# A change to a kernel

A Trainium2 kernel in raw Bass. Each change is traced through the code before it is run; then its result is given, and at the end why.

## The inputs

The reference program's inputs, by name, type and shape:

~~~text
x: float32 [1024, 128]
src: int32 [32768]
dst: int32 [32768]
edge_attr_64: float32 [32768, 64]
L0_gnn_mW1: float32 [320, 256]
L0_gnn_mb1: float32 [256]
L0_gnn_mW2: float32 [256, 256]
L0_gnn_mb2: float32 [256]
L0_gnn_mW3: float32 [256, 128]
L0_gnn_mb3: float32 [128]
L0_gnn_uW1: float32 [384, 256]
L0_gnn_ub1: float32 [256]
L0_gnn_uW2: float32 [256, 256]
L0_gnn_ub2: float32 [256]
L0_gnn_uW3: float32 [256, 128]
L0_gnn_ub3: float32 [128]
L1_gnn_W: float32 [128, 128]
L1_gnn_b: float32 [128]
~~~

## The kernel

This version passes the check below. Parts that the changes do not touch are left out, as marked.

~~~python
from contextlib import ExitStack
import concourse.bass as bass
from concourse import mybir
P = 128
ALU = mybir.AluOpType
ACT = mybir.ActivationFunctionType
F32 = mybir.dt.float32
F32R = mybir.dt.float32r
BF16 = mybir.dt.bfloat16
F16 = mybir.dt.float16
I32 = mybir.dt.int32
AX_X = mybir.AxisListType.X
LN_EPS = 1e-5
def gnn_preln_kernel(nc, x, src_cols, dst_cols, edge_attr_t, mW1, mb1, mW2, mb2_cols, mW3, mb3,
                     uW1, ub1_cols, uW2, ub2_cols, uW3, ub3, gcn_W, gcn_b, out):
    N, D = x.shape
    TILES = src_cols.shape[1]
    ED = edge_attr_t.shape[0]
    H = mW2.shape[0]
    NC = N // P
    KH = H // P
    GT = 4
    GE = GT * P
    GROUPS = TILES // GT
    HB = 512
    NH = N // HB
    HC = NC // NH
    halves_by_m = [(n, m) for n in range(NH) for m in range(KH)]
    RING = 4
    AT = 3
    PAIR_ATT = 32
    assert D == P and 2 * ED == P and H == 2 * P and GROUPS % 2 == 0
    table_a = nc.dram_tensor("table_a", [N, H], F32).ap()
    table_b = nc.dram_tensor("table_b", [N, H], F32).ap()
    with ExitStack() as ctx:
        def sb(name, shape, dt=F32):
            return ctx.enter_context(nc.sbuf_tensor(name, shape, dt))
        def sem(name):
            return ctx.enter_context(nc.semaphore(name))
        bank = [ctx.enter_context(nc.psum_tensor(f"bank{i}", [P, HB], F32)) for i in range(8)]
        acc_bank = bank[0:2]
        z1_bank = bank[2:4]
        z1t_bank = bank[4]
        z2_bank = bank[5:7]
        msg_bank = bank[7]
        tab_bank = [bank[2], bank[3], bank[0], bank[1]]
        u1_bank = [bank[2:4], bank[4:6]]
        u2_bank = [bank[6:8], bank[0:2]]
        u3_bank = bank[2:4]
        h2t_bank = bank[4:6]
        xw_bank = bank[6:8]
        agg_bank = bank[0:2]
        x_sb = sb("x_sb", [P, NC, D])
        ends_i = sb("ends_i", [P, 2, TILES], I32)
        src_i, dst_i = ends_i[:, 0, :], ends_i[:, 1, :]
        w1_sb = sb("w1_sb", [P, 2, H])
        w1e_sb = sb("w1e_sb", [P, H])
        b1_row = sb("b1_row", [1, H])
        w2_sb = sb("w2_sb", [P, KH, H])
# ... lines 60 to 62 left out
        u1_sb = sb("u1_sb", [P, 3, H])
        ub1_sb = sb("ub1_sb", [P, KH])
        u2_sb = sb("u2_sb", [P, KH, H])
        ub2_sb = sb("ub2_sb", [P, KH])
# ... lines 67 to 71 left out
        iota_h = sb("iota_h", [P, N], F16)
        ident = sb("ident", [P, P])
        ones_bf = sb("ones_bf", [P, P], BF16)
        zeros_bf = sb("zeros_bf", [P, HB], BF16)
        ones_row = sb("ones_row", [1, P])
        ones_col = sb("ones_col", [P, 1])
# ... lines 78 to 93 left out
        tab_sb = sb("tab_sb", [P, NC, 2, H])
        uh_sb = sb("uh_sb", [P, KH, N])
        xb_sb = sb("xb_sb", [P, NC, D])
        src_f = sb("src_f", [P, TILES])
# ... lines 98 to 103 left out
        chunk_f = sb("chunk_f", [P, TILES])
        back_iota = sb("back_iota", [1, GROUPS])
        hi_f = sb("hi_f", [1, NC])
        lo_f = sb("lo_f", [1, NC])
# ... lines 108 to 110 left out
        range_i = sb("range_i", [1, NC, 4], I32)
        oh_src_c = sb("oh_src_c", [P, GT, N], BF16)
        oh_dst_c = sb("oh_dst_c", [P, RING, GT, P], BF16)
        off_dst = sb("off_dst", [P, AT, P], F16)
        c_sb = sb("c_sb", [P, 2, N])
# ... lines 116 to 172 left out
        tab_ready = sem("tab_ready")
        tab_stored = sem("tab_stored")
        uh_psum = sem("uh_psum")
        uh_ready = sem("uh_ready")
# ... lines 177 to 181 left out
        c_hot_dve = sem("c_hot_dve")
        c_hot_act = sem("c_hot_act")
        off_made = sem("off_made")
        c_used = sem("c_used")
        c_psum = sem("c_psum")
        c_ready = sem("c_ready")
        ct_psum = sem("ct_psum")
        ct_ready = sem("ct_ready")
# ... lines 190 to 230 left out
        def exists(g):
            return not isinstance(g, int) or 0 <= g < GROUPS
        def wait(engine, semaphore, value):
            if not isinstance(value, int) or value > 0:
                engine.wait_ge(semaphore, value)
        UNUSED = GT * (RING - 1)
        def visits(engine, c):
            first_visit = engine.value_load(range_i[0:1, c, 0:1], min_val=0, max_val=NC * GROUPS)
            end_visit = engine.value_load(range_i[0:1, c, 1:2], min_val=1, max_val=NC * GROUPS)
            shift = engine.value_load(range_i[0:1, c, 2:3], min_val=-NC * GROUPS, max_val=GROUPS)
            def tile0_of(visit):
                return GT * nc.s_assert_within(
                    visit + shift, 0, GROUPS - 1,
                    skip_runtime_bounds_check_because="visits of a chunk run over its range of groups")
            return first_visit, end_visit, tile0_of
        FIRST = -3
        def run_groups(engine, group, start, after=None):
            for g in range(start, 2):
                group(g, g % 2, g // 2)
                if after and g in after:
                    after[g]()
            with engine.Fori(1, GROUPS // 2 - 2) as i:
                for b in range(2):
                    group(2 * i + b, b, i)
            for g in range(GROUPS - 4, GROUPS + 1):
                group(g, g % 2, g // 2)
        @block.sync
        def _(sp):
# ... lines 259 to 281 left out
            def load_edges(g, b):
                cols = edge_attr_t[:, bass.ds(g * GE, GE)]
                sp.dma_start(e_raw[0:ED, b, :], cols).then_inc(e_loaded[b], 16)
                sp.dma_start(e_raw[ED:P, b, :], cols).then_inc(e_loaded[b], 16)
            load_edges(0, 0)
            load_edges(1, 1)
            sp.wait_ge(tab_ready, NC)
            sp.dma_start(table_a.rearrange("(c p) n -> p c n", p=P), tab_sb[:, :, 0, :]).then_inc(tab_stored, 16)
            sp.dma_start(table_b.rearrange("(c p) n -> p c n", p=P), tab_sb[:, :, 1, :]).then_inc(tab_stored, 16)
# ... lines 291 to 294 left out
            for half in range(NH):
                sp.wait_ge(out_ready, half + 1)
                c0, c1 = half * NC // NH, (half + 1) * NC // NH
                sp.dma_start(out[c0 * P:c1 * P, :].rearrange("(c p) d -> p c d", p=P),
                             o_sb[:, c0:c1, :]).then_inc(stored, 16)
            sp.wait_ge(stored, 16 * NH)
        @block.gpsimd
        def _(pool):
            steps = [0]
            def step(ins):
                steps[0] += 1
                ins.then_inc(pool_step, 1)
                pool.wait_ge(pool_step, steps[0])
            nc.gpsimd.iota(iota_f[:, :], pattern=[[1, N]], base=0, channel_multiplier=0,
                           allow_small_or_imprecise_dtypes=True).then_inc(consts_pool, 1)
            nc.gpsimd.memset(ones_bf[:, :], 1.0).then_inc(consts_pool, 1)
            nc.gpsimd.memset(zeros_bf[:, :], 0.0).then_inc(consts_pool, 1)
            nc.gpsimd.memset(ones_row[:, :], 1.0).then_inc(consts_pool, 1)
            nc.gpsimd.memset(ones_col[:, :], 1.0).then_inc(consts_pool, 1)
            nc.gpsimd.iota(back_iota[:, :], pattern=[[-1, GROUPS]], base=GROUPS, channel_multiplier=0,
                           allow_small_or_imprecise_dtypes=True).then_inc(consts_pool, 1)
            step(nc.gpsimd.memset(ident[:, :], 0.0))
            nc.gpsimd.affine_select(out=ident[:, :], in_=ident[:, :], compare_op=ALU.not_equal, fill=1.0,
# ... lines 318 to 326 left out
            def gather_src(p, s, n):
                b, q = s // 2, s % 2
                wait(pool, z1_ready, p - 3)
                copied = p + 1
                if not isinstance(p, int):
                    copied = pool.to_reg(copied)
                nc.gpsimd.tensor_copy(gidx[:, s, :, :], ends_i[:, :, bass.ds(p * 2, 2)]).then_inc(gidx_ready, 1)
# ... lines 334 to 341 left out
            def gather_dst(p, s, n):
                b, q = s // 2, s % 2
                landed = 16 * (n + 1)
                if not isinstance(p, int):
                    landed = pool.to_reg(landed)
                for t in range(2):
# ... lines 348 to 354 left out
            def gather_step(p, s, n):
                if not isinstance(p, int) or p + 1 < 2 * GROUPS:
                    gather_src(p + 1, (s + 1) % 4, n + (s + 1) // 4)
                gather_dst(p, s, n)
            gather_src(0, 0, 0)
            for s in range(4):
                gather_step(s, s, 0)
            with pool.Fori(1, GROUPS // 2 - 1) as i:
                for s in range(4):
                    gather_step(4 * i + s, s, i)
            for s in range(4):
                gather_step(2 * GROUPS - 4 + s, s, GROUPS // 2 - 1)
        @block.tensor
        def _(pe):
            pe.wait_ge(consts_pool, 7)
            for c in range(NC):
                if c % HC == 0:
                    pe.wait_ge(h_ready, c // HC + 1)
                mm = nc.tensor.transpose(bank[c // HC][:, (c % HC) * P:(c % HC + 1) * P], h_sb[:, c, :], ident[:, :])
                if c % HC == HC - 1:
                    mm.then_inc(ht_psum, 1)
            pe.wait_ge(chunks_marked, 1)
            marks = in_chunk.rearrange("p c (g t) -> p t (c g)", t=GT)
            for t in range(GT):
                mm = nc.tensor.matmul(bank[4][0:1, :], ones_bf[:, 0:1], marks[:, t, :], start=(t == 0),
                                      stop=(t == GT - 1))
            mm.then_inc(marks_psum, 1)
            pe.wait_ge(w_lo_ready, W1_SPLITS)
            for c in range(NC):
                if c == 0 or c == 3:
                    pe.wait_ge(h_lo_ready, 1 if c == 0 else 2)
                if c >= 4:
                    pe.wait_ge(tab_ready, c - 3)
                to = tab_bank[c % 4][:, :]
                part = slice(c * P, (c + 1) * P)
                nc.tensor.matmul(to, h_hi[:, part], w1_hi[:, :], start=True, stop=False, skip_group_check=True)
                nc.tensor.matmul(to, h_hi[:, part], w1_lo[:, :], start=False, stop=False, skip_group_check=True)
                nc.tensor.matmul(to, h_lo[:, part], w1_hi[:, :], start=False, stop=False, skip_group_check=True)
                nc.tensor.matmul(to[:, 0:H], one_r[:, :], b1_hi[:, :], start=False, stop=False, skip_group_check=True)
                nc.tensor.matmul(to[:, 0:H], one_r[:, :], b1_lo[:, :], start=False, stop=True,
                                 skip_group_check=True).then_inc(tab_psum, 1)
            pe.wait_ge(tab_ready, NC)
            pe.wait_ge(ranges_ready, 1)
            def turn_chunk(c):
                pe.wait_ge(c_ready, c + 1)
                wait(pe, ct_ready, c)
                for s in range(NC):
                    mm = nc.tensor.transpose(bank[6 + s // 4][:, (s % 4) * P:(s % 4 + 1) * P],
                                             c_sb[:, c % 2, s * P:(s + 1) * P], ident[:, :])
                mm.then_inc(ct_psum, 1)
            for c in range(NC):
                first_visit = pe.value_load(range_i[0:1, c, 0:1], min_val=0, max_val=NC * GROUPS)
                end_visit = pe.value_load(range_i[0:1, c, 1:2], min_val=1, max_val=NC * GROUPS)
                cb = bank[2 * (c % 2):2 * (c % 2) + 2]
                if c >= 2:
                    pe.wait_ge(c_ready, c - 1)
                for n in range(NH):
                    nc.tensor.matmul(cb[n][:, :], zeros_bf[:, 0:P], zeros_bf[:, :], start=True, stop=False,
                                     skip_group_check=True)
                with pe.Fori(first_visit, end_visit) as visit:
                    for j in range(GT):
                        if j == 0:
                            pe.wait_ge(c_hot_act, visit + 2)
                        pe.wait_ge(c_hot_dve, visit * GT + (j + 1))
                        for n in range(NH):
                            mm = nc.tensor.matmul(cb[n][:, :], oh_dst_c[:, visit % RING, j, :],
                                                  oh_src_c[:, j, n * HB:(n + 1) * HB],
                                                  start=False, stop=False, skip_group_check=True)
                        mm.then_inc(c_used, 1)
                for n in range(NH):
                    mm = nc.tensor.matmul(cb[n][:, :], zeros_bf[:, 0:P], zeros_bf[:, :], start=False, stop=True,
                                          skip_group_check=True)
                mm.then_inc(c_psum, 1)
                if c:
                    turn_chunk(c - 1)
            def update_of_node(k):
                m, n = k // NH, k % NH
                if k == 0:
                    pe.wait_ge(w_lo_ready, len(splits))
                    pe.wait_ge(c_ready, NC - 1)
                if k >= 2:
                    pe.wait_ge(uh_ready, k - 1)
                to = bank[k % 2][:, :]
                pairs = [x.rearrange("p (b a n) -> p b a n", a=2, n=PAIR_ATT)
                         for x in (to, h_hi[:, n * HB:(n + 1) * HB], h_lo[:, n * HB:(n + 1) * HB])]
                part = slice(m * P, (m + 1) * P)
                for j, (w, x) in enumerate(((u_node_hi, h_hi), (u_node_lo, h_hi), (u_node_hi, h_lo))):
                    nc.tensor.matmul(to, w[:, 0, part], x[:, n * HB:(n + 1) * HB], start=(j == 0), stop=False,
                                     skip_group_check=True)
                for w, x in ((u_node_hi, 1), (u_node_lo, 1), (u_node_hi, 2)):
                    for a in range(2):
                        mm = nc.tensor.matmul(pairs[0][:, :, a, :], w[:, 1, part], pairs[x][:, :, 1 - a, :],
                                              start=False, stop=(w is u_node_hi and x == 2), skip_group_check=True)
                mm.then_inc(uh_psum, 1)
            def first_layer(g, b, q):
                if q == 0:
                    pe.wait_ge(e_ready, g + 1)
                for t in range(2):
                    ee = e_hl[:, b, (2 * q + t) * P:(2 * q + t + 1) * P]
                    to = z1_bank[q][:, t * H:(t + 1) * H]
                    nc.tensor.matmul(to, ee, w1e_hi[:, :], start=(t == 0), stop=False, skip_group_check=True)
                    mm = nc.tensor.matmul(to, ee, w1e_lo[:, :], start=False, stop=True, skip_group_check=True)
                mm.then_inc(z1_psum, 1)
            def transpose_pair(g, q):
                wait(pe, z1_ready, 2 * g + q + 1)
                wait(pe, h1_lo_ready, 2 * g + q)
                for k in range(KH):
                    for t in range(2):
                        mm = nc.tensor.transpose(z1t_bank[:, (2 * k + t) * P:(2 * k + t + 1) * P],
                                                 z1_sb[:, q, t, k * P:(k + 1) * P], ident[:, :])
                mm.then_inc(z1t_psum, 1)
            def second_layer(g, b, m):
                if m == 0:
                    pe.wait_ge(h1_lo_ready, 2 * g + 2)
                wait(pe, h2_ready, 2 * g + m - 1)
                parts = [(w, a, k) for w, a in ((w2_hi, h1_hi), (w2_lo, h1_hi), (w2_hi, h1_lo)) for k in range(KH)]
                for n, (w, a, k) in enumerate(parts):
                    mm = nc.tensor.matmul(z2_bank[m][:, :], w[:, k, m * P:(m + 1) * P], a[:, b, k, :],
                                          start=(n == 0), stop=(n == len(parts) - 1))
                mm.then_inc(z2_psum, 1)
            def messages(g, tiles):
                if tiles[0] == 0:
                    pe.wait_ge(h2_ready, 2 * g + 2)
                    wait(pe, m_lo_ready, g)
                for t in tiles:
                    for k in range(KH):
                        mm = nc.tensor.matmul(msg_bank[:, t * D:(t + 1) * D], h2_sb[:, k, t * P:(t + 1) * P],
                                              w3_sb[:, k, :], start=(t == 0 and k == 0), stop=(k == KH - 1),
                                              skip_group_check=True)
                mm.then_inc(m_psum, 1)
            def scatter(g, b, t):
                if t == 0:
                    pe.wait_ge(m_lo_ready, g + 1)
                pe.wait_ge(inc_ready, GT * g + (t + 1))
                for part in (m_hi, m_lo):
                    for n in range(NH):
                        mm = nc.tensor.matmul(acc_bank[n][:, :], part[:, b, t, :], inc[:, t, n * HB:(n + 1) * HB],
                                              start=False, stop=False, skip_group_check=True)
                mm.then_inc(scattered, 1)
            def start_sums():
                pe.wait_ge(cb3_ready, 1)
                for c in range(NC):
                    nc.tensor.matmul(acc_bank[c // 4][:, (c % 4) * P:(c % 4 + 1) * P], cb3[:, c, :], ident[:, :],
                                     start=(c % 4 == 0), stop=False, skip_group_check=True)
            def group(g, b, i):
                now, nxt, ahead, past = exists(g), exists(g + 1), exists(g + 2), exists(g - 1)
                if now:
                    second_layer(g, b, 0)
                if nxt:
                    transpose_pair(g + 1, 0)
                if now:
                    second_layer(g, b, 1)
                if past:
                    scatter(g - 1, 1 - b, 0)
                if nxt:
                    transpose_pair(g + 1, 1)
                if past:
                    scatter(g - 1, 1 - b, 1)
                if now:
                    messages(g, (0, 1))
                if ahead:
                    first_layer(g + 2, b, 0)
                if now:
                    messages(g, (2, 3))
                if ahead:
                    first_layer(g + 2, b, 1)
                if past:
                    scatter(g - 1, 1 - b, 2)
                    scatter(g - 1, 1 - b, 3)
                if isinstance(g, int) and g == 0:
                    start_sums()
            def before_first_layer():
                update_of_node(0)
                update_of_node(1)
                pe.wait_ge(c_ready, NC)
            def before_second_layer():
                update_of_node(2)
                update_of_node(3)
                pe.wait_ge(ct_ready, NC)
                pe.wait_ge(uh_ready, KH * NH)
            run_groups(pe, group, FIRST, {-3: before_first_layer, -2: lambda: turn_chunk(NC - 1),
                                          -1: before_second_layer})
            for n, m in halves_by_m:
                if m == 0:
                    pe.wait_ge(sum_ready[n], 1)
                nc.tensor.matmul(u1_bank[n][m][:, :], u1_sb[:, 1, m * P:(m + 1) * P], sum_t[:, n * HB:(n + 1) * HB],
                                 start=True, stop=True).then_inc(u1_psum, 1)
            for n, m in halves_by_m:
                if m == 0:
                    pe.wait_ge(u1_ready, KH * (n + 1))
                for kk in range(KH):
                    mm = nc.tensor.matmul(u2_bank[n][m][:, :], u2_sb[:, kk, m * P:(m + 1) * P],
                                          uh_sb[:, kk, n * HB:(n + 1) * HB], start=(kk == 0), stop=(kk == KH - 1))
                mm.then_inc(u2_psum, 1)
            for c in range(NC):
                if c % HC == 0:
                    pe.wait_ge(u2_ready, KH * (c // HC + 1))
                for kk in range(KH):
                    mm = nc.tensor.matmul(u3_bank[c // HC][:, (c % HC) * D:(c % HC + 1) * D],
                                          u_a[:, kk, c * P:(c + 1) * P], u3_sb[:, kk, :],
                                          start=(kk == 0 and c % HC == 0), stop=(kk == KH - 1), skip_group_check=True)
                mm.then_inc(u3_psum, 1)
            def turn_h(n):
                pe.wait_ge(h2n_ready, n + 1)
                for c in range(n * HC, (n + 1) * HC):
                    mm = nc.tensor.transpose(h2t_bank[n][:, (c % HC) * P:(c % HC + 1) * P], h_sb[:, c, :], ident[:, :])
                mm.then_inc(h2t_psum, 1)
            def times_w(n):
                pe.wait_ge(h2t_ready, n + 1)
                for c in range(n * HC, (n + 1) * HC):
                    mm = nc.tensor.matmul(xw_bank[n][:, (c % HC) * D:(c % HC + 1) * D], h_t[:, c * P:(c + 1) * P],
                                          gw_sb[:, :], start=(c % HC == 0), stop=True, skip_group_check=True)
                mm.then_inc(xw_psum, 1)
            def aggregate(n, chunks):
                pe.wait_ge(y_ready, n + 1)
                for c in chunks:
                    for s in range(n * HC, (n + 1) * HC):
                        mm = nc.tensor.matmul(agg_bank[c // HC][:, (c % HC) * D:(c % HC + 1) * D],
                                              ct_sb[:, s, c * P:(c + 1) * P], y_sb[:, s, :],
                                              start=(s == 0 and c % HC == 0), stop=(s == NC - 1), skip_group_check=True)
                    if n == NH - 1:
                        mm.then_inc(agg_psum, 1)
            turn_h(0)
# ... lines 578 to 584 left out
        def _(act):
# ... lines 586 to 591 left out
            nc.scalar.activation(root[:, 0, :], root[:, 0, :], ACT.Sqrt).then_inc(std_ready, 1)
            for n in range(NH):
                act.wait_ge(ht_psum, n + 1)
                nc.scalar.activation(h_hi[:, n * HB:(n + 1) * HB], bank[n][:, :], ACT.Relu).then_inc(h_hi_ready, 1)
            for c in range(NC):
                act.wait_ge(tab_psum, c + 1)
                nc.scalar.copy(tab_sb[:, c, :, :].rearrange("p t n -> p (t n)"), tab_bank[c % 4][:, :]).then_inc(tab_ready, 1)
            act.wait_ge(ld_w, 16 * 14)
            nc.scalar.activation(u_node[:, 1, :], u1_sb[:, 2, :], ACT.Copy, scale=-1.0).then_inc(u_node_ready, 1)
# ... lines 601 to 605 left out
            def split_edges(g, b, n):
                act.wait_ge(e_loaded[b], 32 * (n + 1))
                wait(act, z1_psum, 2 * (g - 1))
                nc.scalar.copy(e_hl[:, b, :], e_raw[:, b, :]).then_inc(e_cast, 1)
            def relu_pair(g, b, q):
                act.wait_ge(z1t_psum, 2 * g + q + 1)
                wait(act, z2_psum, 2 * g - 2)
                nc.scalar.activation(h1_hi[:, b, :, q * 2 * P:(q + 1) * 2 * P],
                                     z1t_bank[:, :].rearrange("p (k e) -> p k e", k=KH), ACT.Relu).then_inc(h1_hi_ready, 1)
            def relu_second(g, m):
                act.wait_ge(z2_psum, 2 * g + m + 1)
                wait(act, m_psum, 2 * g)
                nc.scalar.activation(h2_sb[:, m, :], z2_bank[m][:, :], ACT.Relu, bias=b2_sb[:, m:m + 1]).then_inc(h2_ready, 1)
            def distance(g, t):
                wait(act, inc_ready, GT * g + (t - 3))
                nc.scalar.activation(dist[:, t, :], iota_h[:, :], ACT.Abs,
                                     bias=neg_mid[:, bass.ds(g * GT + t, 1)]).then_inc(dist_ready, 1)
            def high_messages(g, b):
                act.wait_ge(m_psum, 2 * g + 2)
                wait(act, scattered, GT * (g - 1))
                nc.scalar.copy(m_hi[:, b, :, :].rearrange("p t d -> p (t d)"), msg_bank[:, :]).then_inc(m_hi_ready, 1)
            def group(g, b, i):
                now, nxt = exists(g), exists(g + 1)
                if now:
                    relu_second(g, 0)
                if nxt:
                    relu_pair(g + 1, 1 - b, 0)
                if now:
                    relu_second(g, 1)
                    distance(g, 1)
                if nxt:
                    relu_pair(g + 1, 1 - b, 1)
                if exists(g + 3):
                    split_edges(g + 3, 1 - b, i + 1 + b)
                if now:
                    distance(g, 2)
                    high_messages(g, b)
                    distance(g, 3)
                if nxt:
                    distance(g + 1, 0)
            for g in (FIRST, FIRST + 1):
                group(g, g % 2, g // 2)
            def chunk_rows(c):
                first_visit, end_visit, tile0_of = visits(act, c)
                with act.Fori(first_visit, end_visit) as visit:
                    tile0 = tile0_of(visit)
                    act.wait_ge(c_hot_act, visit + 1)
                    for j in range(AT):
                        nc.scalar.activation(off_dst[:, j, :], iota_h[:, c * P:(c + 1) * P], ACT.Abs,
                                             bias=neg_dst[:, bass.ds(tile0 + j, 1)]).then_inc(off_made, 1)
                    act.wait_ge(off_made, AT * visit + AT)
                    act.wait_ge(c_used, visit * GT + 1)
                    nc.scalar.activation(oh_dst_c[:, visit % RING, 0:AT, :], off_dst[:, :, :], ACT.Relu,
                                         bias=ones_col[:, :], scale=-1.0).then_inc(c_hot_act, 1)
            def counts_out(c):
                act.wait_ge(c_psum, c + 1)
                wait(act, ct_psum, c - 1)
                for n in range(NH):
                    cp = nc.scalar.activation(c_sb[:, c % 2, n * HB:(n + 1) * HB], bank[2 * (c % 2) + n][:, :],
                                              ACT.Copy, accum_out=deg_in2[:, c, n:n + 1])
                cp.then_inc(c_ready, 1)
            def transpose_out(c):
                act.wait_ge(ct_psum, c + 1)
                for n in range(NH):
                    cp = nc.scalar.copy(ct_sb[:, 4 * n:4 * n + 4, c * P:(c + 1) * P],
                                        bank[6 + n][:, :].rearrange("p (s d) -> p s d", s=4))
                cp.then_inc(ct_ready, 1)
            nc.scalar.copy(off_dst[:, 0, 0:1], ones_col[:, :]).then_inc(c_hot_act, 1)
            act.wait_ge(mids_ready, 1)
            act.wait_ge(ranges_ready, 1)
            for c in range(NC):
                chunk_rows(c)
                if c >= 2:
                    transpose_out(c - 2)
                if c >= 1:
                    counts_out(c - 1)
            counts_out(NC - 1)
            transpose_out(NC - 2)
            def take_update(k):
                m, n = k // NH, k % NH
                act.wait_ge(uh_psum, k + 1)
                nc.scalar.activation(uh_sb[:, m, n * HB:(n + 1) * HB], bank[k % 2][:, :], ACT.Identity,
                                     bias=ub1_sb[:, m:m + 1]).then_inc(uh_ready, 1)
            take_update(0)
            take_update(1)
            transpose_out(NC - 1)
            def rest_of_update():
                take_update(2)
                take_update(3)
            run_groups(act, group, FIRST + 2, {-1: rest_of_update})
            act.wait_ge(scattered, GT * GROUPS)
            nc.scalar.copy(sum_t[:, 0:HB], acc_bank[0][:, :]).then_inc(sum_ready[0], 1)
            for k, (n, m) in enumerate(halves_by_m):
                act.wait_ge(u1_added, k + 1)
                nc.scalar.activation(uh_sb[:, m, n * HB:(n + 1) * HB], uh_sb[:, m, n * HB:(n + 1) * HB],
                                     ACT.Relu).then_inc(u1_ready, 1)
            for k, (n, m) in enumerate(halves_by_m):
                act.wait_ge(u2_psum, k + 1)
                nc.scalar.activation(u_a[:, m, n * HB:(n + 1) * HB], u2_bank[n][m][:, :], ACT.Relu,
                                     bias=ub2_sb[:, m:m + 1]).then_inc(u2_ready, 1)
            for n in range(NH):
                half = slice(n * HC, (n + 1) * HC)
                act.wait_ge(var2_ready, n + 1)
                nc.scalar.activation(root[:, :, half], root[:, :, half], ACT.Sqrt).then_inc(std2_ready, 1)
            for n in range(NH):
                act.wait_ge(h2t_psum, n + 1)
                nc.scalar.activation(h_t[:, n * HB:(n + 1) * HB], h2t_bank[n][:, :], ACT.Relu).then_inc(h2t_ready, 1)
            for n in range(NH):
                half = slice(n * HC, (n + 1) * HC)
                act.wait_ge(pre_ready, n + 1)
                nc.scalar.activation(o_sb[:, half, :], o_sb[:, half, :], ACT.Gelu).then_inc(gelu_ready, 1)
        @block.vector
        def _(dve):
            steps = [0]
            def step(ins):
                steps[0] += 1
                ins.then_inc(dve_step, 1)
            def settle():
                dve.wait_ge(dve_step, steps[0])
            def row_stats(rows, chunks, ready):
                for c in chunks:
                    step(nc.vector.bn_stats(stats[:, c, :], rows[:, c, :]))
                settle()
                for c in chunks:
                    step(nc.vector.bn_aggr(mv[:, c, :], stats[:, c, :]))
                settle()
                part = slice(chunks[0], chunks[-1] + 1)
                nc.vector.tensor_scalar(root[:, 0, part], mv[:, part, 1], LN_EPS, None, ALU.add).then_inc(ready, 1)
            def normalise(rows, chunks, roots, final):
                part = slice(chunks[0], chunks[-1] + 1)
                step(nc.vector.reciprocal(inv_root[:, 0:roots, part], root[:, 0:roots, part]))
                settle()
                for c in chunks:
                    hh = nc.vector.tensor_scalar(h_sb[:, c, :], rows[:, c, :], mv[:, c, 0:1], rstd[:, c:c + 1],
                                                 ALU.subtract, ALU.mult)
                hh.then_inc(final, 1)
# ... lines 742 to 753 left out
            dve.wait_ge(std_ready, 1)
            for n in range(NH):
                normalise(x_sb, range(n * HC, (n + 1) * HC), 1, h_ready)
            for c in range(NC):
                mark = nc.vector.tensor_scalar(in_chunk[:, c, :], chunk_f[:, :], float(c), None, ALU.is_equal)
            mark.then_inc(chunks_marked, 1)
            for n in range(NH):
                part = slice(n * HB, (n + 1) * HB)
                dve.wait_ge(h_hi_ready, n + 1)
                nc.vector.scalar_tensor_tensor(h_lo[:, part], bank[n][:, :], 0.0, h_hi[:, part].bitcast(F32),
# ... lines 764 to 811 left out
            def low_edges(g, b):
                dve.wait_ge(e_cast, g + 1)
                nc.vector.tensor_tensor(e_hl[ED:P, b, :], e_raw[ED:P, b, :], e_hl[ED:P, b, :].bitcast(F32),
                                        ALU.subtract).then_inc(e_ready, 1)
            def add_gathered(g, b, q, n):
                dve.wait_ge(z1_psum, 2 * g + q + 1)
                for t in range(2):
                    dve.wait_ge(gb_done[b][2 * q + t], 16 * (n + 1))
                wait(dve, z1t_psum, 2 * g + q - 1)
                nc.vector.tensor_tensor(z1_sb[:, q, :, :].rearrange("p t n -> p (t n)"), z1_bank[q][:, :],
                                        g_sb[:, b, 2 * q:2 * q + 2, :].rearrange("p t n -> p (t n)"),
                                        ALU.add).then_inc(z1_ready, 1)
            def low_pair(g, b, q):
                dve.wait_ge(h1_hi_ready, 2 * g + q + 1)
                part = slice(q * 2 * P, (q + 1) * 2 * P)
                nc.vector.scalar_tensor_tensor(h1_lo[:, b, :, part], z1t_bank[:, :].rearrange("p (k e) -> p k e", k=KH),
                                               0.0, h1_hi[:, b, :, part].bitcast(F32), ALU.max,
                                               ALU.subtract).then_inc(h1_lo_ready, 1)
            def low_messages(g, b):
                dve.wait_ge(m_hi_ready, g + 1)
                nc.vector.tensor_tensor(m_lo[:, b, :, :].rearrange("p t d -> p (t d)"), msg_bank[:, :],
                                        m_hi[:, b, :, :].rearrange("p t d -> p (t d)").bitcast(F32),
                                        ALU.subtract).then_inc(m_lo_ready, 1)
            def incidence(g, t):
                dve.wait_ge(dist_ready, GT * g + (t + 1))
                wait(dve, scattered, GT * g + (t - 3))
                tile = bass.ds(g * GT + t, 1)
                nc.vector.tensor_scalar(inc[:, t, :], dist[:, t, :], half_gap[:, tile], times[:, tile],
                                        ALU.is_equal, ALU.mult).then_inc(inc_ready, 1)
            def group(g, b, i):
                now, nxt, ahead, past = exists(g), exists(g + 1), exists(g + 2), exists(g - 1)
                if past:
                    incidence(g - 1, 2)
                    incidence(g - 1, 3)
                if nxt:
                    low_pair(g + 1, 1 - b, 0)
                if now:
                    incidence(g, 0)
                if nxt:
                    low_pair(g + 1, 1 - b, 1)
                if exists(g + 3):
                    low_edges(g + 3, 1 - b)
                if ahead:
                    add_gathered(g + 2, b, 0, i + 1)
                if now:
                    incidence(g, 1)
                if ahead:
                    add_gathered(g + 2, b, 1, i + 1)
                if now:
                    low_messages(g, b)
            def starts_in_node(c):
                dve.wait_ge(ct_ready, c + 1)
                step(nc.vector.tensor_reduce(deg_out2[:, c, :], ct_sb[:, :, c * P:(c + 1) * P], AX_X, ALU.add))
            def degrees():
                for c in range(NC - 3, NC):
                    starts_in_node(c)
                step(nc.vector.tensor_tensor(deg_in[:, :], deg_in2[:, :, 0], deg_in2[:, :, 1], ALU.add))
                settle()
                step(nc.vector.tensor_reduce(deg_out[:, :], deg_out2[:, :, :].rearrange("p c s -> p s c"), AX_X, ALU.add))
                step(nc.vector.tensor_scalar(root[:, 1, :], deg_in[:, :], 1.0, None, ALU.add))
                settle()
                step(nc.vector.tensor_tensor(cnt[:, :], deg_in[:, :], deg_out[:, :], ALU.add))
                settle()
                for c in range(NC):
                    cb = nc.vector.tensor_scalar(cb3[:, c, :], b3_all[:, :], cnt[:, c:c + 1], None, ALU.mult)
                cb.then_inc(cb3_ready, 1)
            group(FIRST, FIRST % 2, FIRST // 2)
            nc.vector.memset(oh_src_c[:, 0, :], 0.0).then_inc(c_used, UNUSED)
            nc.vector.tensor_copy(range_i[:, :, 3], hi_f[:, :]).then_inc(ranges_ready, 1)
            dve.wait_ge(ranges_ready, 1)
            for c in range(NC):
                if c >= 3:
                    starts_in_node(c - 3)
                first_visit, end_visit, tile0_of = visits(dve, c)
                with dve.Fori(first_visit, end_visit) as visit:
                    tile0 = tile0_of(visit)
                    dve.wait_ge(c_used, visit * GT + 1)
                    for j in range(AT, GT):
                        nc.vector.tensor_scalar(oh_dst_c[:, visit % RING, j, :], iota_h[:, c * P:(c + 1) * P],
                                                dst_f[:, bass.ds(tile0 + j, 1)], None, ALU.is_equal)
                    for j in range(GT):
                        dve.wait_ge(c_used, visit * GT + (UNUSED - GT + j + 1))
                        nc.vector.tensor_scalar(oh_src_c[:, j, :], iota_h[:, :],
                                                src_f[:, bass.ds(tile0 + j, 1)], None,
                                                ALU.is_equal).then_inc(c_hot_dve, 1)
            run_groups(dve, group, FIRST + 1, {-1: degrees})
            dve.wait_ge(scattered, GT * GROUPS)
            nc.vector.tensor_copy(sum_t[:, HB:N], acc_bank[1][:, :]).then_inc(sum_ready[1], 1)
            for k, (n, m) in enumerate(halves_by_m):
                dve.wait_ge(u1_psum, k + 1)
                nc.vector.tensor_tensor(uh_sb[:, m, n * HB:(n + 1) * HB], u1_bank[n][m][:, :],
                                        uh_sb[:, m, n * HB:(n + 1) * HB], ALU.add).then_inc(u1_added, 1)
            chunks_of = [range(n * HC, (n + 1) * HC) for n in range(NH)]
            def residual(n):
                half = slice(n * HC, (n + 1) * HC)
                dve.wait_ge(u3_psum, HC * (n + 1))
                step(nc.vector.tensor_tensor(x1_sb[:, half, :].rearrange("p c d -> p (c d)"), u3_bank[n][:, :],
                                             xb_sb[:, half, :].rearrange("p c d -> p (c d)"), ALU.add))
            dve.wait_ge(xb_ready, 1)
            residual(0)
            settle()
# ... lines 913 to 918 left out
            normalise(x1_sb, chunks_of[1], 2, h2n_ready)
            for n in range(NH):
                dve.wait_ge(xw_psum, n + 1)
                for c in chunks_of[n]:
                    yy = nc.vector.tensor_scalar(y_sb[:, c, :], xw_bank[n][:, (c % HC) * D:(c % HC + 1) * D],
                                                 dinv[:, c:c + 1], None, ALU.mult)
                yy.then_inc(y_ready, 1)
            dve.wait_ge(y_ready, NH)
            for c in range(NC):
                step(nc.vector.scalar_tensor_tensor(o_sb[:, c, :], y_sb[:, c, :], dinv[:, c:c + 1], gb_all[:, :],
                                                    ALU.mult, ALU.add))
            settle()
            for n in range(NH):
                dve.wait_ge(agg_psum, HC * (n + 1))
                for c in chunks_of[n]:
                    pre = nc.vector.scalar_tensor_tensor(o_sb[:, c, :], agg_bank[n][:, (c % HC) * D:(c % HC + 1) * D],
                                                         dinv[:, c:c + 1], o_sb[:, c, :], ALU.mult, ALU.add)
                pre.then_inc(pre_ready, 1)
            for n in range(NH):
                half = slice(n * HC, (n + 1) * HC)
                dve.wait_ge(gelu_ready, n + 1)
                nc.vector.tensor_tensor(o_sb[:, half, :], o_sb[:, half, :], x1_sb[:, half, :],
                                        ALU.add).then_inc(out_ready, 1)
def kernel(**inputs):
    import numpy as np
    import concourse.bacc as bacc
    from concourse.bass_utils import run_bass_kernel_spmd
    a = {k: np.asarray(v) for k, v in inputs.items()}
    tiles = a["src"].shape[0] // P
    def columns(v, n):
        return np.ascontiguousarray(v.reshape(-1, n).T)
    def row(v):
        return np.ascontiguousarray(v.reshape(1, -1))
    L = "L0_gnn_"
# ... lines 953 to 967 left out
    args = [nc.dram_tensor(k, list(v.shape), mybir.dt.from_np(v.dtype), kind="ExternalInput").ap()
            for k, v in arrays.items()]
    out = nc.dram_tensor("out", list(a["x"].shape), F32, kind="ExternalOutput").ap()
# ... lines 971 to 974 left out
~~~

## The check

Each version is built for the chip and then run in the instruction-level simulator with its race detector on. The run must end, and the outputs must be finite and agree with the reference within bounds. A version can fail by a data race, a semaphore race, a deadlock, NaN or inf, wrong values, a read of memory that it has not written, or a refusal by the build. The simulator fills memory that was never written with NaN and refuses most reads of bytes that still belong to an earlier tile.

## Change 1, to the kernel above

~~~diff
--- before.py
+++ after.py
@@ -39,9 +39,9 @@
             return ctx.enter_context(nc.semaphore(name))
         bank = [ctx.enter_context(nc.psum_tensor(f"bank{i}", [P, HB], F32)) for i in range(8)]
         acc_bank = bank[0:2]
-        z1_bank = bank[2:4]
-        z1t_bank = bank[4]
-        z2_bank = bank[5:7]
+        z1_bank = bank[4:6]
+        z1t_bank = bank[2]
+        z2_bank = [bank[3], bank[6]]
         msg_bank = bank[7]
         tab_bank = [bank[2], bank[3], bank[0], bank[1]]
         u1_bank = [bank[2:4], bank[4:6]]
@@ -393,45 +393,11 @@
                 nc.tensor.matmul(to[:, 0:H], one_r[:, :], b1_hi[:, :], start=False, stop=False, skip_group_check=True)
                 nc.tensor.matmul(to[:, 0:H], one_r[:, :], b1_lo[:, :], start=False, stop=True,
                                  skip_group_check=True).then_inc(tab_psum, 1)
-            pe.wait_ge(tab_ready, NC)
-            pe.wait_ge(ranges_ready, 1)
-            def turn_chunk(c):
-                pe.wait_ge(c_ready, c + 1)
-                wait(pe, ct_ready, c)
-                for s in range(NC):
-                    mm = nc.tensor.transpose(bank[6 + s // 4][:, (s % 4) * P:(s % 4 + 1) * P],
-                                             c_sb[:, c % 2, s * P:(s + 1) * P], ident[:, :])
-                mm.then_inc(ct_psum, 1)
-            for c in range(NC):
-                first_visit = pe.value_load(range_i[0:1, c, 0:1], min_val=0, max_val=NC * GROUPS)
-                end_visit = pe.value_load(range_i[0:1, c, 1:2], min_val=1, max_val=NC * GROUPS)
-                cb = bank[2 * (c % 2):2 * (c % 2) + 2]
-                if c >= 2:
-                    pe.wait_ge(c_ready, c - 1)
-                for n in range(NH):
-                    nc.tensor.matmul(cb[n][:, :], zeros_bf[:, 0:P], zeros_bf[:, :], start=True, stop=False,
-                                     skip_group_check=True)
-                with pe.Fori(first_visit, end_visit) as visit:
-                    for j in range(GT):
-                        if j == 0:
-                            pe.wait_ge(c_hot_act, visit + 2)
-                        pe.wait_ge(c_hot_dve, visit * GT + (j + 1))
-                        for n in range(NH):
-                            mm = nc.tensor.matmul(cb[n][:, :], oh_dst_c[:, visit % RING, j, :],
-                                                  oh_src_c[:, j, n * HB:(n + 1) * HB],
-                                                  start=False, stop=False, skip_group_check=True)
-                        mm.then_inc(c_used, 1)
-                for n in range(NH):
-                    mm = nc.tensor.matmul(cb[n][:, :], zeros_bf[:, 0:P], zeros_bf[:, :], start=False, stop=True,
-                                          skip_group_check=True)
-                mm.then_inc(c_psum, 1)
-                if c:
-                    turn_chunk(c - 1)
             def update_of_node(k):
                 m, n = k // NH, k % NH
                 if k == 0:
                     pe.wait_ge(w_lo_ready, len(splits))
-                    pe.wait_ge(c_ready, NC - 1)
+                    pe.wait_ge(tab_ready, NC)
                 if k >= 2:
                     pe.wait_ge(uh_ready, k - 1)
                 to = bank[k % 2][:, :]
@@ -446,6 +412,8 @@
                         mm = nc.tensor.matmul(pairs[0][:, :, a, :], w[:, 1, part], pairs[x][:, :, 1 - a, :],
                                               start=False, stop=(w is u_node_hi and x == 2), skip_group_check=True)
                 mm.then_inc(uh_psum, 1)
+            for k in range(KH * NH):
+                update_of_node(k)
             def first_layer(g, b, q):
                 if q == 0:
                     pe.wait_ge(e_ready, g + 1)
@@ -504,6 +472,8 @@
                     transpose_pair(g + 1, 0)
                 if now:
                     second_layer(g, b, 1)
+                if isinstance(g, int) and g == 1:
+                    start_sums()
                 if past:
                     scatter(g - 1, 1 - b, 0)
                 if nxt:
@@ -521,19 +491,47 @@
                 if past:
                     scatter(g - 1, 1 - b, 2)
                     scatter(g - 1, 1 - b, 3)
-                if isinstance(g, int) and g == 0:
-                    start_sums()
-            def before_first_layer():
-                update_of_node(0)
-                update_of_node(1)
-                pe.wait_ge(c_ready, NC)
+            pe.wait_ge(ranges_ready, 1)
+            for g in (FIRST, FIRST + 1):
+                group(g, g % 2, g // 2)
+            pe.wait_ge(uh_ready, KH * NH)
+            def turn_chunk(c):
+                pe.wait_ge(c_ready, c + 1)
+                wait(pe, ct_ready, c)
+                for s in range(NC):
+                    mm = nc.tensor.transpose(bank[6 + s // 4][:, (s % 4) * P:(s % 4 + 1) * P],
+                                             c_sb[:, c % 2, s * P:(s + 1) * P], ident[:, :])
+                mm.then_inc(ct_psum, 1)
+            for c in range(NC):
+                first_visit = pe.value_load(range_i[0:1, c, 0:1], min_val=0, max_val=NC * GROUPS)
+                end_visit = pe.value_load(range_i[0:1, c, 1:2], min_val=1, max_val=NC * GROUPS)
+                cb = bank[2 * (c % 2):2 * (c % 2) + 2]
+                if c >= 2:
+                    pe.wait_ge(c_ready, c - 1)
+                for n in range(NH):
+                    nc.tensor.matmul(cb[n][:, :], zeros_bf[:, 0:P], zeros_bf[:, :], start=True, stop=False,
+                                     skip_group_check=True)
+                with pe.Fori(first_visit, end_visit) as visit:
+                    for j in range(GT):
+                        if j == 0:
+                            pe.wait_ge(c_hot_act, visit + 2)
+                        pe.wait_ge(c_hot_dve, visit * GT + (j + 1))
+                        for n in range(NH):
+                            mm = nc.tensor.matmul(cb[n][:, :], oh_dst_c[:, visit % RING, j, :],
+                                                  oh_src_c[:, j, n * HB:(n + 1) * HB],
+                                                  start=False, stop=False, skip_group_check=True)
+                        mm.then_inc(c_used, 1)
+                for n in range(NH):
+                    mm = nc.tensor.matmul(cb[n][:, 0:2], zeros_bf[:, 0:P], zeros_bf[:, 0:2], start=False, stop=True,
+                                          skip_group_check=True)
+                mm.then_inc(c_psum, 1)
+                if c:
+                    turn_chunk(c - 1)
+            pe.wait_ge(c_ready, NC)
             def before_second_layer():
-                update_of_node(2)
-                update_of_node(3)
+                turn_chunk(NC - 1)
                 pe.wait_ge(ct_ready, NC)
-                pe.wait_ge(uh_ready, KH * NH)
-            run_groups(pe, group, FIRST, {-3: before_first_layer, -2: lambda: turn_chunk(NC - 1),
-                                          -1: before_second_layer})
+            run_groups(pe, group, FIRST + 2, {-1: before_second_layer})
             for n, m in halves_by_m:
                 if m == 0:
                     pe.wait_ge(sum_ready[n], 1)
@@ -643,6 +641,11 @@
                     distance(g, 3)
                 if nxt:
                     distance(g + 1, 0)
+            for k in range(KH * NH):
+                m, n = k // NH, k % NH
+                act.wait_ge(uh_psum, k + 1)
+                nc.scalar.activation(uh_sb[:, m, n * HB:(n + 1) * HB], bank[k % 2][:, :], ACT.Identity,
+                                     bias=ub1_sb[:, m:m + 1]).then_inc(uh_ready, 1)
             for g in (FIRST, FIRST + 1):
                 group(g, g % 2, g // 2)
             def chunk_rows(c):
@@ -681,18 +684,7 @@
                     counts_out(c - 1)
             counts_out(NC - 1)
             transpose_out(NC - 2)
-            def take_update(k):
-                m, n = k // NH, k % NH
-                act.wait_ge(uh_psum, k + 1)
-                nc.scalar.activation(uh_sb[:, m, n * HB:(n + 1) * HB], bank[k % 2][:, :], ACT.Identity,
-                                     bias=ub1_sb[:, m:m + 1]).then_inc(uh_ready, 1)
-            take_update(0)
-            take_update(1)
-            transpose_out(NC - 1)
-            def rest_of_update():
-                take_update(2)
-                take_update(3)
-            run_groups(act, group, FIRST + 2, {-1: rest_of_update})
+            run_groups(act, group, FIRST + 2, {-1: lambda: transpose_out(NC - 1)})
             act.wait_ge(scattered, GT * GROUPS)
             nc.scalar.copy(sum_t[:, 0:HB], acc_bank[0][:, :]).then_inc(sum_ready[0], 1)
             for k, (n, m) in enumerate(halves_by_m):
@@ -882,6 +874,8 @@
             for c in range(NC):
                 if c >= 3:
                     starts_in_node(c - 3)
+                if c == 2:
+                    group(FIRST + 1, (FIRST + 1) % 2, (FIRST + 1) // 2)
                 first_visit, end_visit, tile0_of = visits(dve, c)
                 with dve.Fori(first_visit, end_visit) as visit:
                     tile0 = tile0_of(visit)
@@ -894,7 +888,7 @@
                         nc.vector.tensor_scalar(oh_src_c[:, j, :], iota_h[:, :],
                                                 src_f[:, bass.ds(tile0 + j, 1)], None,
                                                 ALU.is_equal).then_inc(c_hot_dve, 1)
-            run_groups(dve, group, FIRST + 1, {-1: degrees})
+            run_groups(dve, group, FIRST + 2, {0: degrees})
             dve.wait_ge(scattered, GT * GROUPS)
             nc.vector.tensor_copy(sum_t[:, HB:N], acc_bank[1][:, :]).then_inc(sum_ready[1], 1)
             for k, (n, m) in enumerate(halves_by_m):
~~~

### Trace

1. Hunks in order.
 - `z1_bank` becomes banks 4, 5; `z1t_bank` bank 2; `z2_bank` the list of banks 3 and 6.
 - PE: the count loop moves down. `update_of_node` waits `tab_ready` NC instead of `c_ready` NC-1, and all four calls run right after the tables, in banks 0 and 1.
 - PE `group`: `start_sums` moves from the end of g=0 to g=1, before `scatter(0,..,0)`.
 - PE: `ranges_ready` wait, groups -3 and -2, `uh_ready` 4, count loop (closing matmul 2 columns wide), `c_ready` NC, then `run_groups` from -1 with `turn_chunk(NC-1)` after -1.
 - ACT: the four uh evacuations move ahead of groups -3, -2; `transpose_out(NC-1)` moves after group -1.
 - DVE: group(-2) runs at c==2 of the count loop; `run_groups` starts at -1; `degrees` runs after group 0.
 Sizes from the asserts and bank use: KH=2, NC=8, NH=2, HC=4 (the banks hold 1024 nodes).

2. Updates in banks 0, 1. Can the first matmul meet an unfinished reader? The tables used `tab_bank` 2, 3, 0, 1, evacuated by ACT; `pe.wait_ge(tab_ready, NC)` covers all eight. k=2 rewrites bank 0 after `uh_ready` 1, and k=3 rewrites bank 1 after 2. Operands: `h_lo` is covered by the `h_lo_ready` 2 wait at table c=3; the `u_node` halves by `w_lo_ready` at `len(splits)`. The code that makes the splits is partly left out, but every DVE line from `group(FIRST...)` onward is printed and none increments `w_lo_ready`, so DVE cannot be waiting on ACT before making them there.

3. ACT reads `ub1_sb` earlier now. ACT has waited `ld_w, 16 * 14`. The load list is left out. DMAs on one semaphore are not FIFO, as the Trainium skill's DMA page states, so a usable wait has to be the total for its loads; whether `ub1_sb` is counted there cannot be read. This remains a small doubt, not a finding.

4. Start-up cycle? DVE group(-3) is `low_edges(0,0)`, which waits `e_cast` 1. ACT raises it in `split_edges(0,0,0)` (i=-2, b=1, n=-2+1+1=0), now after four `uh_psum` waits. PE reaches those with `tab_ready`, raised earlier by ACT, with `w_lo_ready`, raised in lines left out, and with `uh_ready` from ACT's own take. PE waits `ranges_ready` only after the four updates. DVE then finishes group(-3) and raises `ranges_ready`. There is no cycle.

5. PE group(-3): now, nxt, ahead (-1) and past are all false, so it is empty. Group(-2): ahead is 0, giving `first_layer(0,0,0)` and `(0,0,1)` into banks 4 and 5, with `e_ready` 1 from step 4. Bank 4 held the marks row; the ranges derive from it, and `ranges_ready` is waited first. Bank 5 has had no earlier printed use. `z1_psum` is 2.

6. Do banks 4, 5 stay intact through counting? `cb` is banks 0:2 or 2:4, and `turn_chunk` uses banks 6, 7. Neither touches 4 or 5. Before c=0 writes bank 0, `pe.wait_ge(uh_ready, KH * NH)` has closed ACT's reads. At c=1, banks 2, 3 were freed by `tab_ready` 8.

7. DVE at c==2: group(-2) gives `low_edges(1,1)`, `e_cast` 2, supplied by ACT's group(-2) before its chunks. Then `add_gathered(0,0,q,0)`: `z1_psum` 1 and 2 were raised before PE's count loop, and the `z1t_psum` waits are -1 and 0, skipped. `gb_done` comes from gathers: `z1_ready` waits for p=0..3 are skipped, and the tables are stored by SP after `tab_ready` 8. The printed lines put no counting result upstream of a gather; part of `gather_src` and `gather_dst` is left out. PE and ACT meanwhile stall on `c_hot_dve` and `c_used` and resume when DVE continues. `z1_ready` becomes 2.

8. The 2-column close. Is the count lost in columns 2 to 511? The opening `start=True` matmul writes zeros over all 512 columns and sets their bits, so every count matmul accumulates. The closer adds zero to two columns. Per the Trainium skill's PSUM page, the last flag has no effect beyond 0x0, and a synchronised read mid-group is allowed. Checker bookkeeping: `acc_bank` is read after `stop=False` scatters, and those groups also carry `skip_group_check`. Completion: the TensorE page gives in-order matmul completion, so `c_psum` on the last closer covers both banks. Both operands are bf16 with matching shapes, [P,128] and [P,2].

9. Middle and last chunks. c=2: PE waits `c_ready` 1; ACT runs `counts_out(0)` after `chunk_rows(1)`. c=7: PE waits `c_ready` 6, closes, then `turn_chunk(6)` needs `c_ready` 7 and `ct_ready` 6. ACT did `transpose_out(5)` and `counts_out(6)` within c=7, then `counts_out(7)` needs `ct_psum` 6, from `turn_chunk(5)`. Then `transpose_out(6)` gives `ct_ready` 7.

10. PE group(-1), after `c_ready` 8. `transpose_pair(0,0)` writes bank 2, last read by `counts_out(7)`: closed. ACT group(-1) runs `relu_pair(0,0,0)`, DVE group(-1) runs `low_pair(0,0,0)`, `h1_lo_ready` 1 admits `transpose_pair(0,1)`. `first_layer(1,1,0)` rewrites bank 4 after `z1_ready` 1; q=1 rewrites bank 5 after 2. DVE needs only `ct_ready` 5 for `starts_in_node(4)` at c=7, so it reaches group(-1) without `transpose_out(7)`.

11. `turn_chunk(7)` follows PE group(-1): banks 6, 7 are not touched by that group, and `ct_ready` 7 frees them. ACT reaches `transpose_out(7)` after its group(-1), whose waits are `z1t_psum` 1, 2, `z1_psum` 2 and `e_loaded[0]` 64. PE waits `ct_ready` 8 before group 0 writes bank 6 or 7. Bank 3 was freed by `c_ready` 8.

12. `degrees` against `start_sums`. DVE reaches `degrees` after group 0, which ends with `low_messages(0)` on `m_hi_ready` 1. That needs `m_psum` 2 from PE group 0, which no longer contains `start_sums`, so PE completes it. Also `add_gathered(2,0,1)` needs `z1_psum` 6, from `first_layer(2,0,1)` in PE group 0, with `e_ready` 3 from DVE group(-1). `degrees` then needs `ct_ready` 8, already met in step 11, and raises `cb3_ready`. PE group 1 runs `second_layer(1,1,0)` (`h1_lo_ready` 4), `transpose_pair(2,0)` (`z1_ready` 5), `second_layer(1,1,1)`, then `start_sums`: all from DVE group 0 or ACT. Had `start_sums` stayed at g=0 it still would have followed DVE group 0's supplies, so the new place is no tighter.

13. Sums initialised once and first? The first scatter is `scatter(0,0,0)` in PE group 1, the line after `start_sums`. g=1 is an int in `range(-1, 2)`; Fori groups carry register values. Banks 0, 1 were last read by `counts_out(6)`.

14. Steady state with the new banks. Each role has its own bank: 4, 5 z1; 2 z1t; 3, 6 z2; 7 messages; 0, 1 sums. Bank 2 has ACT then DVE readers, ordered by `h1_hi_ready`; PE refills after `h1_lo_ready`. Banks 3 and 6 refill after `h2_ready` 2g+m-1.

15. Tail. u1 banks 2:6: z1t closed by `h1_lo_ready` in the last `second_layer`, bank 3 by `h2_ready` in `messages`, banks 4, 5 by `z1_ready`. u2 banks 6, 7: by `h2_ready` and `m_lo_ready`; banks 0, 1 by both `sum_ready`. `uh_sb` is rewritten by DVE only after `u1_psum`, beyond PE's `uh_ready` 4.

16. Weighing. No printed line gives a cycle or an unordered access. The riskiest new access is `transpose_pair(0,0)` into bank 2 just after the last chunk, closed by `pe.wait_ge(c_ready, NC)`; next is the DVE wait on gathers at c==2. Residual doubts are the unseen load list for `ub1_sb` and the unseen gather lines. The forecast is a pass.

Verdict before the run: it passes the check (chance of passing: 84 in 100).

### Result

The version passed the check.

## Why change 1 passed

A near version deadlocked:

~~~text
DeadlockException: Deadlock detected!
simulate(): machine quiescent with 36 timeline(s) still parked — deadlock:
  core 0 I-1265: parked on SemWait { wait: SyncWait { sync_type: semaphore, id: 161, ant_name: Some("h1_lo_ready"), wait_mode: sem_ge_imm, wait_value: Some(1), wait_reg: None }, receive_overhead_ns: 29 }
  core 0 I-2715: parked on SemWait { wait: SyncWait { sync_type: semaphore, id: 133, ant_name: Some("ct_psum"), wait_mode: sem_ge_imm, wait_value: Some(8), wait_reg: None }, receive_overhead_ns: 8 }
~~~

From that version to this one:

~~~diff
--- before.py
+++ after.py
@@ -685,6 +685,5 @@
             counts_out(NC - 1)
             transpose_out(NC - 2)
-            transpose_out(NC - 1)
-            run_groups(act, group, FIRST + 2)
+            run_groups(act, group, FIRST + 2, {-1: lambda: transpose_out(NC - 1)})
             act.wait_ge(scattered, GT * GROUPS)
             nc.scalar.copy(sum_t[:, 0:HB], acc_bank[0][:, :]).then_inc(sum_ready[0], 1)
~~~

The easiest place to break was the last chunk's transpose. PE now issues `turn_chunk(NC - 1)` after its group -1. Inside that group `transpose_pair(0, 1)` waits `h1_lo_ready` 1, which DVE raises in `low_pair(0, 0, 0)` after `h1_hi_ready` 1 from ACT's `relu_pair(0, 0, 0)`, in ACT's own group -1.

The near version ran `transpose_out(NC - 1)` on ACT before `run_groups`. Its message shows both ends: `ct_psum` 8 fits only `transpose_out(7)`, and `h1_lo_ready` 1 fits only `transpose_pair(0, 1)`. DVE's parked wait on `h1_hi_ready` is not among the printed lines, so that link is likely, read from the code. ACT waited for PE's transposes, PE for DVE, DVE for ACT.

`run_groups(act, group, FIRST + 2, {-1: lambda: transpose_out(NC - 1)})` puts ACT's wait after its group -1, the same place as PE's `before_second_layer`. PE then waits `ct_ready` NC before group 0 writes banks 6 and 7.

The kernel before the change was safe because PE ran `turn_chunk(NC - 1)` after group -2, ahead of `transpose_pair(0, 1)`. The deciding rule comes from code and message: each engine meets its waits in program order, so once PE's `turn_chunk(NC - 1)` stands behind `transpose_pair(0, 1)`, ACT's `transpose_out(NC - 1)` must stand behind `relu_pair(0, 0, 0)`.

On a chip. No chip run of this version is shown, and a pass in the simulator leaves that open.

The trace in hindsight. The forecast was right. Steps 10 and 11 decided it: `relu_pair(0,0,0)` feeds `h1_lo_ready` 1, and ACT reaches `transpose_out(7)` "after its group(-1)". Step 16 ranked bank 2 as the riskiest place instead of this order.

Step 2 is false in "every DVE line from `group(FIRST...)` onward is printed": lines 913 to 918 are left out after `residual(0)`. They follow the wait on `u3_psum`, so the conclusion stands.

Left-out lines carried step 3 (loads counted by `ld_w`), step 4 (who raises `w_lo_ready`), step 5 (ranges from the marks row) and step 7 (parts of the gathers). The pass settles, for the simulated run, that none of these races or blocks.

To carry over. When a producer step is moved past a pipeline group on one engine, trace whether that group needs the consumer engine's own later work, and if it does, move the consumer's wait past the same group on the other engine.
